# Splitting the shared rows into half-row pieces for applying, storing and loading, with a staggered store and load order

A Trainium2 kernel in raw Bass, reviewed for correctness before it was run.

## The reference

~~~python
import numpy as np
import jax
import jax.numpy as jnp
def _softmax(x, axis=-1):
    return jax.nn.softmax(x, axis=axis)
def _gelu(x):
    return jax.nn.gelu(x, approximate=True)
def _silu(x):
    return jax.nn.silu(x)
def _sigmoid(x):
    return jax.nn.sigmoid(x)
def _layernorm(x, axis=-1, eps=1e-5):
    m = jnp.mean(x, axis=axis, keepdims=True)
    v = jnp.var(x, axis=axis, keepdims=True)
    return (x - m) / jnp.sqrt(v + eps)
def _scatter_add(tgt, idx, src, axis=0):
    return tgt.at[idx].add(src)
def _segment_sum(src, seg, n):
    return jax.ops.segment_sum(src, seg, n)
kernel_name = 'mk_conv_preact_d1_conv_nhwc64_5b561b'
def setup_inputs(seed: int = 0):
    np.random.seed(seed)
    _w = jnp.asarray
    def _rec_inputs():
        import jax
        import jax.numpy as jnp
        _gk = jax.random.key(seed)
        x = -8.268e-05 + 0.9999 * jax.random.normal(jax.random.fold_in(_gk, 1), (16, 224, 224, 64), jnp.float32)
        return x
    x = _rec_inputs()
    def _L0_conv_setup():
        import jax, jax.numpy as jnp
        import numpy as np
        K = 1254
        key = jax.random.key(seed)
        k1, k2 = jax.random.split(key)
        x = jax.random.normal(k1, (16, 224, 224, 64), dtype=jnp.float32)
        gating_kernel = jax.random.normal(k2, (2, 2, 64, 1), dtype=jnp.float32) * 0.05
        return {'x': x, 'gating_kernel': gating_kernel}
    _L0_conv_all = _L0_conv_setup()
    _L0_conv_in = {k: v for k, v in _L0_conv_all.items() if k in ('gating_kernel', )}
    del _L0_conv_all
    return {
        "x": x,
        "L0_conv_gating_kernel": _L0_conv_in["gating_kernel"],
    }
def reference(x, L0_conv_gating_kernel):
    import jax
    import jax.numpy as jnp
    def _L0_conv_ref(x, gating_kernel):
        import jax, jax.numpy as jnp
        import numpy as np
        K = 1254
        B, H, W, C = x.shape
        kh, kw = (gating_kernel.shape[0], gating_kernel.shape[1])
        g = jax.lax.conv_general_dilated(x, gating_kernel, window_strides=(kh, kw), padding='VALID', dimension_numbers=('NHWC', 'HWIO', 'NHWC'))[..., 0]
        Ho, Wo = (g.shape[1], g.shape[2])
        n = Ho * Wo
        flat = g.reshape(B, n)
        values, indices = jax.lax.top_k(flat, K)
        batch_idx = jnp.arange(B)[:, None]
        gate = jnp.zeros((B, n), dtype=x.dtype).at[batch_idx, indices].add(values)
        gate = gate.reshape(B, Ho, Wo)
        gate_full = jnp.broadcast_to(gate[:, :, None, :, None], (B, Ho, kh, Wo, kw)).reshape(B, H, W)
        return x * gate_full[..., None]
    def _gn(v, G=32, eps=1e-5):
        B_, H_, W_, C_ = v.shape
        g = v.reshape(B_, H_, W_, G, C_ // G)
        m = jnp.mean(g, axis=(1, 2, 4), keepdims=True)
        s = jnp.var(g, axis=(1, 2, 4), keepdims=True)
        return ((g - m) / jnp.sqrt(s + eps)).reshape(v.shape)
    def _ln_c(v, eps=1e-6):
        m = jnp.mean(v, axis=-1, keepdims=True)
        s = jnp.var(v, axis=-1, keepdims=True)
        return (v - m) / jnp.sqrt(s + eps)
    def _ln_t(v, eps=1e-5):
        m = jnp.mean(v, axis=-1, keepdims=True)
        s = jnp.var(v, axis=-1, keepdims=True)
        return (v - m) / jnp.sqrt(s + eps)
    def _to_tokens(v):
        B_, H_, W_, C_ = v.shape
        return v.reshape(B_, H_ * W_, C_)
    def _from_tokens(t, like):
        return t.reshape(like.shape)
    x = x + _L0_conv_ref(_gn(x), L0_conv_gating_kernel)
    return x
_drawn_inputs = setup_inputs
def setup_inputs(seed=0):
    import zlib
    import numpy as np
    out = dict(_drawn_inputs(seed))
    spreads = {}
    factors = {}
    for name, (base, spread) in spreads.items():
        noise = np.random.default_rng([zlib.crc32(name.encode()), seed]).standard_normal(out[name].shape)
        drawn = base * np.exp(spread * noise) if base else spread * noise
        out[name] = jnp.asarray(drawn.astype(out[name].dtype))
    for name, factor in factors.items():
        out[name] = (out[name] * factor).astype(out[name].dtype)
    return out
~~~

## The kernel before

This version passed the check below.

~~~python
from contextlib import ExitStack
import numpy as np
import concourse.bass as bass
import concourse.mybir as mybir
F32 = mybir.dt.float32
BF16 = mybir.dt.bfloat16
I32 = mybir.dt.int32
ALU = mybir.AluOpType
ACT = mybir.ActivationFunctionType
AX = mybir.AxisListType
TOP = 1254
GROUPS = 32
EPS = 1e-5
BITS = 32
class Image:
    def __init__(self, half, odd, first=False, last=False):
        self.half, self.odd, self.first, self.last = half, odd, first, last
    def count(self, each, plus):
        return self.half * (2 * each) + (each * self.odd + plus)
    def uses(self, each):
        return self.half * each + each
    @property
    def number(self):
        return self.half * 2 + self.odd
    def next(self):
        return Image(self.half + 1, 0) if self.odd else Image(self.half, 1)
def gating_kernel(nc, x, weights, out):
    IMAGES, HEIGHT, WIDTH, CH = x.shape
    P = 128
    PA, PB = 16, 8
    ROWS = HEIGHT // PA
    CHUNKS = ROWS // 2
    BLOCKS = WIDTH // PB // 2
    STRIP = 2 * CH
    ROW = BLOCKS * STRIP
    GATES = CHUNKS * BLOCKS
    SQ = 32
    QUADS = P // SQ
    TURN = ROW // 2
    TURNS = 4
    IMG_TURNS = CHUNKS * TURNS
    PART = BLOCKS * GROUPS
    NORM = HEIGHT * WIDTH * (CH // GROUPS)
    SHARED = 2
    PRIVATE = ROWS - SHARED
    PAD = 32
    assert P == PA * PB and IMAGES % 2 == 0 and PART <= 512
    VECTOR_ORDER = [6, 2]
    POOL_CHUNKS = [0, 1, 3, 4, 5]
    LAST_VECTOR, LAST_POOL = [6, 2, 4, 5], [0, 1, 3]
    LAST_STORES = [0, 2, 4, 1, 5, 3]
    TABLE_ORDER = [6, 0, 1, 2, 3, 4, 5]
    AT_ONCE = 4
    LATE_TURNS = 7
    EARLY_TURNS = 2
    IN_ROUNDS = IMG_TURNS - LATE_TURNS - EARLY_TURNS
    ROUND_TURN = [None] * BITS
    for n in range(IN_ROUNDS - 1):
        ROUND_TURN[n * (BITS - 1) // (IN_ROUNDS - 1)] = EARLY_TURNS + n
    ROUND_TURN[-1] = IMG_TURNS - LATE_TURNS - 1
    LATE_TABLES = {4: 5, 10: 6}
    ROUND_TABLES, ROUND_PRODUCTS = [], []
    waiting = [("turn", 1, 0), ("turn", 1, 1)]
    for r in range(BITS):
        if r in LATE_TABLES:
            waiting = [("table", LATE_TABLES[r], 0), ("table", LATE_TABLES[r], 1)] + waiting
        at_once = 2 if ROUND_TURN[r] is not None else 1
        ROUND_TABLES.append([w[1:] for w in waiting[:at_once] if w[0] == "table"])
        ROUND_PRODUCTS.append([w[1:] for w in waiting[:at_once] if w[0] == "turn"])
        waiting = waiting[at_once:]
        if ROUND_TURN[r] is not None:
            waiting += [("turn", ROUND_TURN[r], 0), ("turn", ROUND_TURN[r], 1)]
    LAST_PRODUCTS = [w[1:] for w in waiting]
    AFTER_GATES = [21] + ["apply"] * 8 + [22, 23, 24, 25, 26, 27]
    ACT_TABLES_LATE = {0: 2, 5: 3, 10: 4}
    ctx = ExitStack()
    with ctx:
        def sb(name, shape, dt=F32):
            return ctx.enter_context(nc.sbuf_tensor(name, shape, dt))
        def psum(name, shape, dt=F32):
            return ctx.enter_context(nc.psum_tensor(name, shape, dt))
        def sem(name):
            return ctx.enter_context(nc.semaphore(name))
        xbuf = sb("xbuf", [P, 2 * PRIVATE + SHARED, ROW])
        parts = sb("parts", [P, GATES, GROUPS])
        turned = sb("turned", [P, 2, TURN])
        unused = sb("unused", [P, 2, TURN], BF16)
        pool_tables = sb("pool_tables", [P, 2, PART])
        spread = sb("spread", [P, 2, BLOCKS, GROUPS])
        identity = sb("identity", [P, P])
        one = sb("one", [P, 1])
        ones_bf = sb("ones_bf", [P, P], BF16)
        row_before = sb("row_before", [P, PA, PB], BF16)
        band_same = sb("band_same", [P, PA, PB], BF16)
        band_before = sb("band_before", [P, PA, PB], BF16)
        quad_same = sb("quad_same", [P, QUADS])
        combine_w = sb("combine_w", [P, CHUNKS - 1 + P])
        in_group = sb("in_group", [P, GROUPS // 2])
        group_w = sb("group_w", [P, 2, 2, 2, QUADS, GROUPS])
        diagonal = sb("diagonal", [P, SQ])
        w_col = sb("w_col", [P, 2, 2, 2])
        w_group = sb("w_group", [P, GROUPS])
        gate_pad = sb("gate_pad", [P, CHUNKS, PAD])
        gate_t = sb("gate_t", [P, 2 * P])
        sums = sb("sums", [P, 2, 2, ROWS])
        sums2 = sb("sums2", [P, 2, 2])
        own = sb("own", [P, 1])
        group_sums = sb("group_sums", [P, 2, GROUPS])
        stat = sb("stat", [P, 5, GROUPS])
        deviation = sb("deviation", [P, GROUPS])
        shift = sb("shift", [P, 1])
        gates = sb("gates", [P, GATES])
        picked = sb("picked", [P, GATES], BF16)
        equal = sb("equal", [P, GATES], BF16)
        scanned = sb("scanned", [P, GATES], BF16)
        candidate = sb("candidate", [P, 1], I32)
        flip = sb("flip", [P, 1], I32)
        count = sb("count", [P, 1], BF16)
        eq = sb("eq", [P, 3, CHUNKS], BF16)
        eq_rows, eq_cum, eq_before = eq[:, 0], eq[:, 1], eq[:, 2]
        room = sb("room", [P, 1])
        limit = sb("limit", [P, CHUNKS])
        scale_ps = [psum(f"scale_ps{i}", [P, 512]) for i in range(2)]
        offset_ps = [psum(f"offset_ps{i}", [P, 512]) for i in range(2)]
        parts_ps = [psum(f"parts_ps{i}", [P, 512]) for i in range(2)]
        misc_ps = psum("misc_ps", [P, 512])
        sums_ps = misc_ps[:, 0:2 * GROUPS].rearrange("p (s g) -> p s g", s=2)
        total_ps = misc_ps[:, 128:129]
        above_ps = misc_ps[:, 129:130]
        before_ps = misc_ps[:, 136:136 + CHUNKS]
        gate_ps = misc_ps[:, 256:512]
        w_loaded = sem("w_loaded")
        settled = sem("settled")
        loaded = [[sem(f"loaded{o}_{r}") for r in range(ROWS)] for o in range(2)]
        stored = [[sem(f"stored{o}_{r}") for r in range(ROWS)] for o in range(2)]
        const_step = sem("const_step")
        w_ready = sem("w_ready")
        w_summed = sem("w_summed")
        turn_ready = sem("turn_ready")
        turn_done = sem("turn_done")
        part_done = sem("part_done")
        combine_ready = sem("combine_ready")
        combine_done = sem("combine_done")
        combine_read = sem("combine_read")
        norm_ready = sem("norm_ready")
        spread_ready = sem("spread_ready")
        spread_step = sem("spread_step")
        parts_copied = sem("parts_copied")
        sums_ready = sem("sums_ready")
        sums_added = sem("sums_added")
        var_ready = sem("var_ready")
        dev_ready = sem("dev_ready")
        step = sem("step")
        combined = sem("combined")
        count_ready = sem("count_ready")
        total_ready = sem("total_ready")
        ties_ready = sem("ties_ready")
        ties_added = sem("ties_added")
        gate_ready = sem("gate_ready")
        gate_turned = sem("gate_turned")
        gate_copied = sem("gate_copied")
        scale_ready = sem("scale_ready")
        offset_ready = sem("offset_ready")
        vec_scaled = sem("vec_scaled")
        vec_applied = sem("vec_applied")
        tables_copied = sem("tables_copied")
        pool_scaled = sem("pool_scaled")
        pool_applied = sem("pool_applied")
        NV, NP = len(VECTOR_ORDER), len(POOL_CHUNKS)
        LAST = Image(IMAGES // 2 - 1, 1, last=True)
        def vector_chunks(image):
            return LAST_VECTOR if image.last else VECTOR_ORDER
        def pool_chunks(image):
            return LAST_POOL if image.last else POOL_CHUNKS
        def slot(odd, row):
            return ROWS + row if odd and row < PRIVATE else row
        def x_row(odd, row):
            return xbuf[:, slot(odd, row), :]
        DMA_COUNT = 16
        def dram_row(t, image, row):
            v = t[image.number].rearrange("(a t) (b w) c -> a b t (w c)", a=PA, b=PB)
            return v[:, :, row, :]
        def table_bank(image, n):
            return (n + CHUNKS * image.odd) % 2
        def combine_bank(image):
            return (CHUNKS - 1 + CHUNKS * image.odd) % 2
        def run(phase, turns, eng):
            last = IMAGES // 2 - 1
            first = Image(0, 0, True)
            if turns:
                for k in range(IMG_TURNS):
                    turns(first, k)
            phase(first, None, Image(0, 1))
            with eng.Fori(0, last) as t:
                phase(Image(t, 1), Image(t, 0), Image(t + 1, 0))
                phase(Image(t + 1, 0), Image(t, 1), Image(t + 1, 1))
            phase(LAST, Image(last, 0), None)
        block = ctx.enter_context(nc.Block())
        @block.sync
        def _(sp):
            with nc.allow_non_contiguous_dma("256 weights, once"):
                for i in range(QUADS):
                    for kh in range(2):
                        sp.dma_start(w_col[i * SQ:(i + 1) * SQ, kh], weights[kh].rearrange(
                            "kw (h u) o -> u kw (h o)", u=SQ)).then_inc(w_loaded, 16)
            def settle():
                sp.sem_inc(settled, 1)
            def load(image, row):
                sp.dma_start(x_row(image.odd, row), dram_row(x, image, row))\
                  .then_inc(loaded[image.odd][row], DMA_COUNT)
            def store(image, row):
                chunk, second = row // 2, row % 2
                if chunk in pool_chunks(image):
                    sp.wait_ge(pool_applied, image.count(4 * NP, 4 * pool_chunks(image).index(chunk) + 2 * second + 2))
                else:
                    sp.wait_ge(vec_applied, image.count(4 * NV, 4 * vector_chunks(image).index(chunk) + 2 * second + 2))
                settle()
                sp.dma_start(dram_row(out, image, row), x_row(image.odd, row))\
                  .then_inc(stored[image.odd][row], DMA_COUNT)
            def freed(image, row):
                sp.wait_ge(stored[image.odd][row], image.uses(DMA_COUNT))
                settle()
            def phase(image, load1, load2):
                image1 = image.next()
                image2 = image1.next()
                for c, loads, to in [(CHUNKS - 1, load1, image1)] + [(c, load2, image2) for c in
                                                                     (LAST_STORES if image.last else range(CHUNKS - 1))]:
                    rows = [2 * c, 2 * c + 1]
                    for row in rows:
                        store(image, row)
                    for row in rows:
                        if loads:
                            freed(image, row)
                            load(to, row)
            first, second = Image(0, 0, True), Image(0, 1)
            for row in range(ROWS):
                load(first, row)
            for row in range(PRIVATE):
                load(second, row)
            phase(first, True, True)
            last = IMAGES // 2 - 1
            with sp.Fori(0, last - 1) as t:
                phase(Image(t, 1), True, True)
                phase(Image(t + 1, 0), True, True)
            phase(Image(last - 1, 1), True, True)
            phase(Image(last, 0), True, False)
            phase(LAST, False, False)
            for odd in range(2):
                for row in range(ROWS):
                    freed(Image(last, odd), row)
        W_CONSTS = 3 + 2 + 8
        CONSTS = W_CONSTS + 9 + 1 + 4 + 5 + 1
        @block.gpsimd
        def _(pool):
            n = 0
            def done(ins):
                nonlocal n
                n += 1
                ins.then_inc(const_step, 1)
                pool.wait_ge(const_step, n)
            def keep(t, base, step_q, pattern):
                done(nc.gpsimd.affine_select(out=t, in_=t, compare_op=ALU.is_ge, fill=0.0, base=base,
                                             pattern=pattern, channel_multiplier=step_q))
            def one_at_zero(t, base, pattern):
                done(nc.gpsimd.affine_select(out=t, in_=t, compare_op=ALU.not_equal, fill=1.0, base=base,
                                             pattern=pattern, channel_multiplier=1))
            for t, v in ((group_w, 0.0), (quad_same, 1.0), (in_group, 1.0)):
                done(nc.gpsimd.memset(t[:], v))
            keep(quad_same[:, :], 0, 1, [[-SQ, QUADS]])
            keep(quad_same[:, :], SQ - 1, -1, [[SQ, QUADS]])
            for j in range(0, P, 32):
                keep(in_group[j:j + 32, :], 0, 1, [[-2, GROUPS // 2]])
                keep(in_group[j:j + 32, :], 1, -1, [[2, GROUPS // 2]])
            assert n == W_CONSTS, n
            for t, v in ((identity, 0.0), (one, 1.0), (ones_bf, 1.0), (row_before, 1.0), (band_same, 1.0),
                         (band_before, 1.0), (diagonal, 0.0), (gate_pad, 0.0), (combine_w, 0.0)):
                done(nc.gpsimd.memset(t[:], v))
            one_at_zero(identity[:, :], 0, [[-1, P]])
            for j in range(0, P, 32):
                one_at_zero(diagonal[j:j + 32, :], 0, [[-1, SQ]])
            keep(band_same[:], 0, 1, [[-PB, PA], [0, PB]])
            keep(band_same[:], PB - 1, -1, [[PB, PA], [0, PB]])
            keep(row_before[:], 0, 1, [[-PB, PA], [0, PB]])
            keep(row_before[:], -1, -1, [[PB, PA], [1, PB]])
            keep(band_before[:], -1, -1, [[PB, PA], [0, PB]])
            done(nc.gpsimd.memset(gate_pad[:, :, BLOCKS:BLOCKS + 1], 1.0))
            def view(odd, row, w):
                return x_row(odd, row).rearrange("p (n w g t) -> p w n g t", n=BLOCKS, w=2, t=2)[:, w]
            def table(j):
                return pool_tables[:, j, :].rearrange("p (n g) -> p n g", g=GROUPS).unsqueeze(3)\
                    .to_broadcast([P, BLOCKS, GROUPS, 2])
            def phase(image):
                pool.wait_ge(norm_ready, image.count(1, 1))
                if not image.first:
                    pool.wait_ge(offset_ready, image.count(CHUNKS, 0))
                d = diagonal[:, 0:BLOCKS].unsqueeze(2).to_broadcast([P, BLOCKS, GROUPS])
                for j, row in ((0, 1), (1, 3)):
                    ins = nc.gpsimd.tensor_tensor(spread[:, j, :, :], d, stat[:, row:row + 1, :].to_broadcast([P, BLOCKS, GROUPS]),
                                                  ALU.mult)
                ins.then_inc(spread_step, 1)
                pool.wait_ge(spread_step, image.count(1, 1))
                nc.gpsimd.tensor_tensor(spread[:, 0, :, :], spread[:, 0, :, :],
                                        diagonal[:, BLOCKS:BLOCKS + 1].unsqueeze(2).to_broadcast([P, BLOCKS, GROUPS]),
                                        ALU.add).then_inc(spread_ready, 1)
                for k, chunk in enumerate(pool_chunks(image)):
                    for second in (0, 1):
                        row = 2 * chunk + second
                        if not second:
                            pool.wait_ge(tables_copied, image.count(2 * NP, 2 * k + 1))
                        for w in (0, 1):
                            v = view(image.odd, row, w)
                            nc.gpsimd.tensor_tensor(v, v, table(0), ALU.mult).then_inc(pool_scaled, 1)
                        if not second:
                            pool.wait_ge(tables_copied, image.count(2 * NP, 2 * k + 2))
                        for w in (0, 1):
                            v = view(image.odd, row, w)
                            pool.wait_ge(pool_scaled, image.count(4 * NP, 4 * k + 2 * second + w + 1))
                            nc.gpsimd.tensor_tensor(v, v, table(1), ALU.add).then_inc(pool_applied, 1)
            assert n == CONSTS, n
            last = IMAGES // 2 - 1
            with pool.Fori(0, last) as t:
                phase(Image(t, 0))
                phase(Image(t, 1))
            phase(Image(last, 0))
            phase(LAST)
        @block.scalar
        def _(act):
            def turn(image, k):
                y, row, h = turned[:, k % 2, :], k // 2, k % 2
                act.wait_ge(turn_ready, image.count(IMG_TURNS, k + 1))
                if k or not image.first:
                    act.wait_ge(turn_done, image.count(IMG_TURNS, k))
                nc.scalar.activation(unused[:, 0, :], y, ACT.Identity, accum_out=sums[:, 0, h, row:row + 1])
                nc.scalar.activation(unused[:, 1, :], y, ACT.Square,
                                     accum_out=sums[:, 1, h, row:row + 1]).then_inc(turn_done, 1)
                if k % TURNS == 1 and k > 1:
                    copy_parts(image, k // TURNS - 1)
                if k == IMG_TURNS - 1:
                    copy_parts(image, CHUNKS - 1)
            def copy_parts(image, c):
                act.wait_ge(part_done, image.count(IMG_TURNS, TURNS * (c + 1)))
                if c == 0 and not image.first:
                    act.wait_ge(combined, image.count(1, 0))
                nc.scalar.activation(parts[:, c * BLOCKS:(c + 1) * BLOCKS, :],
                                     parts_ps[(c + image.odd * CHUNKS) % 2][:, 0:PART]
                                     .rearrange("p (n g) -> p n g", g=GROUPS),
                                     ACT.Identity).then_inc(parts_copied, 1)
            def pool_tables_copy(image, k):
                n = TABLE_ORDER.index(POOL_CHUNKS[k])
                for ready, ps, j, through in ((scale_ready, scale_ps, 0, pool_scaled),
                                              (offset_ready, offset_ps, 1, pool_applied)):
                    if k or not image.first:
                        act.wait_ge(through, image.count(4 * NP, 4 * k))
                    act.wait_ge(ready, image.count(CHUNKS, n + 1))
                    nc.scalar.activation(pool_tables[:, j, :], ps[table_bank(image, n)][:, 0:PART], ACT.Identity)\
                      .then_inc(tables_copied, 1)
            def phase(image, before, after):
                act.wait_ge(var_ready, image.count(1, 1))
                nc.scalar.activation(deviation[:, :], stat[:, 2, :], ACT.Sqrt).then_inc(dev_ready, 1)
                for k in range(IMG_TURNS - LATE_TURNS):
                    if before and k in ACT_TABLES_LATE:
                        pool_tables_copy(before, ACT_TABLES_LATE[k])
                    if after:
                        turn(after, k)
                for k in range(IMG_TURNS - LATE_TURNS, IMG_TURNS):
                    if k == IMG_TURNS - LATE_TURNS + 1:
                        pool_tables_copy(image, 0)
                    if k == IMG_TURNS - TURNS:
                        pool_tables_copy(image, 1)
                    if after:
                        turn(after, k)
            run(phase, turn, act)
            for k in range(2, len(LAST_POOL)):
                pool_tables_copy(LAST, k)
        @block.tensor
        def _(pe):
            pe.wait_ge(const_step, CONSTS)
            pe.wait_ge(w_ready, 1)
            ones = one[:, 0:1].to_broadcast([P, P])
            for n in range(8):
                w = group_w[:, n // 4, n // 2 % 2, n % 2].rearrange("p i g -> p (i g)")
                mm = nc.tensor.matmul(misc_ps[:, 0:P], ones, w, start=n == 0, stop=n == 7)
            mm.then_inc(w_summed, 1)
            def turn(image, k, halves=(0, 1)):
                chunk, row, h = k // TURNS, k // 2 % 2, k % 2
                if k % TURNS == 0 and (chunk >= 2 or not image.first):
                    pe.wait_ge(parts_copied, image.count(CHUNKS, chunk - 1))
                pe.wait_ge(turn_ready, image.count(IMG_TURNS, k + 1))
                y = turned[:, k % 2, :].rearrange("p (n w v) -> p w n v", w=2, v=SQ)
                for kw in halves:
                    mm = nc.tensor.matmul(parts_ps[(chunk + image.odd * CHUNKS) % 2][:, 0:PART],
                                          group_w[:, row, kw, h].rearrange("p i g -> p (i g)"), y[:, kw],
                                          start=(k % TURNS == 0 and kw == 0), stop=(k % TURNS == TURNS - 1 and kw == 1))
                if 1 in halves:
                    mm.then_inc(part_done, 1)
            def tables(image, n, which=(0, 1)):
                chunk = TABLE_ORDER[n]
                half = chunk // 4
                q = chunk - 3 * half
                for j in which:
                    ready, ps = ((scale_ready, scale_ps), (offset_ready, offset_ps))[j]
                    if n >= 2 or not image.first:
                        prev, ago = TABLE_ORDER[n - 2], 0 if n >= 2 else 1
                        if prev in POOL_CHUNKS:
                            pe.wait_ge(tables_copied, image.count(2 * NP, 2 * POOL_CHUNKS.index(prev) + j + 1 - 2 * NP * ago))
                        else:
                            pe.wait_ge(vec_scaled if j == 0 else vec_applied,
                                       image.count(4 * NV, 4 * VECTOR_ORDER.index(prev) + 4 - 4 * NV * ago))
                    nc.tensor.matmul(ps[table_bank(image, n)][:, 0:PART],
                                     gate_t[q * 32:q * 32 + BLOCKS + 1, half * P:(half + 1) * P],
                                     spread[q * 32:q * 32 + BLOCKS + 1, j, :, :].rearrange("p n g -> p (n g)"),
                                     start=True, stop=True).then_inc(ready, 1)
            def phase(image, before, after):
                pe.wait_ge(sums_ready, image.count(1, 1))
                nc.tensor.matmul(misc_ps[:, 0:2 * GROUPS], ones, group_sums[:, :, :].rearrange("p s g -> p (s g)"),
                                 start=True, stop=True).then_inc(sums_added, 1)
                if before:
                    tables(before, AT_ONCE)
                if after:
                    turn(after, 0)
                pe.wait_ge(combine_ready, image.count(1, 1))
                pe.wait_ge(parts_copied, image.count(CHUNKS, CHUNKS))
                for c in range(CHUNKS):
                    mm = nc.tensor.matmul(parts_ps[combine_bank(image)][:, 0:PART], combine_w[:, CHUNKS - 1 - c:CHUNKS - 1 - c + P],
                                          parts[:, c * BLOCKS:(c + 1) * BLOCKS, :].rearrange("p n v -> p (n v)"),
                                          start=c == 0, stop=c == CHUNKS - 1)
                mm.then_inc(combine_done, 1)
                for r in range(BITS):
                    pe.wait_ge(count_ready, image.count(BITS, r + 1))
                    nc.tensor.matmul(total_ps, ones_bf[:, :], count[:, :], start=True, stop=True)\
                      .then_inc(total_ready, 1)
                    if before:
                        for n, j in ROUND_TABLES[r]:
                            tables(before, n, (j,))
                    if after:
                        for k, kw in ROUND_PRODUCTS[r]:
                            turn(after, k, (kw,))
                pe.wait_ge(ties_ready, image.count(1, 1))
                nc.tensor.matmul(above_ps, ones_bf[:, :], count[:, :], start=True, stop=True)
                flat = "q a b -> q (a b)"
                nc.tensor.matmul(before_ps, row_before[:].rearrange(flat), eq_rows[:, :], start=True, stop=False)
                nc.tensor.matmul(before_ps, band_same[:].rearrange(flat), eq_before[:, :], start=False, stop=False)
                nc.tensor.matmul(before_ps, band_before[:].rearrange(flat),
                                 eq_cum[:, CHUNKS - 1:CHUNKS].to_broadcast([P, CHUNKS]), start=False, stop=True)\
                  .then_inc(ties_added, 1)
                if after:
                    for k, kw in LAST_PRODUCTS:
                        turn(after, k, (kw,))
                pe.wait_ge(gate_ready, image.count(1, 1))
                for h in (0, 1):
                    mm = nc.tensor.transpose(gate_ps[:, h * P:(h + 1) * P],
                                             gate_pad[:, 3 * h:3 * h + 4, :].rearrange("p k n -> p (k n)"), identity[:, :])
                mm.then_inc(gate_turned, 1)
                pe.wait_ge(gate_copied, image.count(1, 1))
                pe.wait_ge(spread_ready, image.count(1, 1))
                tables(image, 0)
                tables(image, 1)
                for k in range(IMG_TURNS - LATE_TURNS, IMG_TURNS):
                    if k in (IMG_TURNS - LATE_TURNS + 2, IMG_TURNS - TURNS):
                        tables(image, 2 if k < IMG_TURNS - TURNS else 3)
                    if after:
                        turn(after, k)
            run(phase, turn, pe)
            for n in range(AT_ONCE, CHUNKS):
                tables(LAST, n)
        @block.vector
        def _(dve):
            dve.wait_ge(w_loaded, 2 * QUADS * 16)
            dve.wait_ge(const_step, W_CONSTS)
            half = [P, QUADS, GROUPS // 2]
            for kh in (0, 1):
                for kw in (0, 1):
                    for h in (0, 1):
                        ins = nc.vector.scalar_tensor_tensor(
                            group_w[:, kh, kw, h, :, h * GROUPS // 2:(h + 1) * GROUPS // 2],
                            quad_same[:, :].unsqueeze(2).to_broadcast(half), w_col[:, kh, kw, h:h + 1],
                            in_group[:, :].unsqueeze(1).to_broadcast(half), ALU.mult, ALU.mult)
            ins.then_inc(w_ready, 1)
            dve.wait_ge(w_summed, 1)
            nc.vector.tensor_copy(w_group[:, :], misc_ps[:, 0:GROUPS])
            dve.wait_ge(const_step, CONSTS)
            def turn(image, k):
                row, h = k // 2, k % 2
                if h == 0:
                    dve.wait_ge(loaded[image.odd][row], image.uses(DMA_COUNT))
                if k >= 2 or not image.first:
                    dve.wait_ge(turn_done, image.count(IMG_TURNS, k - 1))
                    dve.wait_ge(part_done, image.count(IMG_TURNS, k - 1))
                src = x_row(image.odd, row).rearrange("p (m h u) -> p h m u", h=2, u=SQ)[:, h]
                dst = turned[:, k % 2, :].rearrange("p (m v) -> p m v", v=SQ)
                nc.vector.transpose(dst, src).then_inc(turn_ready, 1)
            def bulk(image, n):
                chunk = vector_chunks(image)[n]
                k = TABLE_ORDER.index(chunk)
                def view(second, w):
                    return x_row(image.odd, 2 * chunk + second).rearrange("p (n w g t) -> p w n g t", n=BLOCKS, w=2, t=2)[:, w]
                def table(ps):
                    return ps[table_bank(image, k)][:, 0:PART].rearrange("p (n g) -> p n g", g=GROUPS).unsqueeze(3)\
                        .to_broadcast([P, BLOCKS, GROUPS, 2])
                for second in (0, 1):
                    if not second:
                        dve.wait_ge(scale_ready, image.count(CHUNKS, k + 1))
                    for w in (0, 1):
                        v = view(second, w)
                        nc.vector.tensor_tensor(v, v, table(scale_ps), ALU.mult).then_inc(vec_scaled, 1)
                        yield
                    if not second:
                        dve.wait_ge(offset_ready, image.count(CHUNKS, k + 1))
                    for w in (0, 1):
                        v = view(second, w)
                        dve.wait_ge(vec_scaled, image.count(4 * NV, 4 * n + 2 * second + w + 1))
                        nc.vector.tensor_tensor(v, v, table(offset_ps), ALU.add).then_inc(vec_applied, 1)
                        yield
            def phase(image, before, after):
                steps = 0
                def chain(ins):
                    nonlocal steps
                    steps += 1
                    ins.then_inc(step, 1)
                    dve.wait_ge(step, image.count(STEPS, steps))
                def rows(t):
                    return t[:, :].rearrange("p (k n) -> p k n", n=BLOCKS)
                late = bulk(before, NV - 1) if before else iter(())
                dve.wait_ge(turn_done, image.count(IMG_TURNS, IMG_TURNS))
                chain(nc.vector.tensor_reduce(sums2[:], sums[:], AX.X, ALU.add))
                nc.vector.tensor_tensor(group_sums[:, :, :].rearrange("p s (h g) -> p s h g", h=2),
                                        in_group[:, :].unsqueeze(1).unsqueeze(1).to_broadcast([P, 2, 2, GROUPS // 2]),
                                        sums2[:].unsqueeze(3).to_broadcast([P, 2, 2, GROUPS // 2]), ALU.mult)\
                  .then_inc(sums_ready, 1)
                if after:
                    turn(after, 0)
                dve.wait_ge(sums_added, image.count(1, 1))
                chain(nc.vector.tensor_scalar(stat[:, 0:2, :], sums_ps, 1.0 / NORM, None, ALU.mult))
                chain(nc.vector.tensor_tensor(stat[:, 3, :], stat[:, 0, :], stat[:, 0, :], ALU.mult))
                chain(nc.vector.tensor_tensor(stat[:, 4, :], stat[:, 1, :], stat[:, 3, :], ALU.subtract))
                nc.vector.tensor_scalar(stat[:, 2, :], stat[:, 4, :], 0.0, EPS, ALU.max, ALU.add).then_inc(var_ready, 1)
                if after:
                    turn(after, 1)
                dve.wait_ge(dev_ready, image.count(1, 1))
                chain(nc.vector.reciprocal(stat[:, 1, :], deviation[:, :]))
                chain(nc.vector.tensor_tensor(stat[:, 3, :], stat[:, 1, :], stat[:, 1, :], ALU.mult))
                chain(nc.vector.tensor_tensor(stat[:, 4, :], stat[:, 3, :], stat[:, 2, :], ALU.mult))
                chain(nc.vector.tensor_scalar(stat[:, 4, :], stat[:, 4, :], -0.5, 1.5, ALU.mult, ALU.add))
                chain(nc.vector.tensor_tensor(stat[:, 1, :], stat[:, 1, :], stat[:, 4, :], ALU.mult))
                chain(nc.vector.scalar_tensor_tensor(stat[:, 4, :], stat[:, 1, :], 1.0, diagonal[:, :], ALU.mult,
                                                     ALU.mult, accum_out=own[:, :]))
                nc.vector.tensor_scalar(combine_w[:, CHUNKS - 1:CHUNKS - 1 + P:SQ], quad_same[:, :], own[:, 0:1], None, ALU.mult)\
                  .then_inc(combine_ready, 1)
                nc.vector.scalar_tensor_tensor(stat[:, 3, :], stat[:, 0, :], -1.0, stat[:, 1, :], ALU.mult, ALU.mult)\
                  .then_inc(norm_ready, 1)
                dve.wait_ge(norm_ready, image.count(1, 1))
                chain(nc.vector.scalar_tensor_tensor(stat[:, 4, :], stat[:, 3, :], 1.0, w_group[:, :], ALU.mult,
                                                     ALU.mult, accum_out=shift[:, :]))
                for _ in range(6):
                    next(late, None)
                dve.wait_ge(combine_done, image.count(1, 1))
                nc.vector.transpose(parts[:, 0:BLOCKS, :], parts_ps[combine_bank(image)][:, 0:PART].rearrange("p (n v) -> p n v", v=SQ))\
                  .then_inc(combine_read, 1)
                dve.wait_ge(combine_read, image.count(1, 1))
                nc.vector.tensor_scalar(rows(gates), parts[:, 0:BLOCKS, 0:CHUNKS].rearrange("p n k -> p k n"),
                                        shift[:, 0:1], None, ALU.add).then_inc(combined, 1)
                dve.wait_ge(combined, image.count(1, 1))
                chain(nc.vector.memset(candidate[:, :], 0))
                for r in range(BITS):
                    nc.vector.tensor_scalar(picked[:, :], gates[:, :], candidate[:, 0:1].bitcast(F32), None, ALU.is_ge,
                                            ALU.add, accum_out=count[:, :]).then_inc(count_ready, 1)
                    if ROUND_TURN[r] is None:
                        next(late, None)
                    elif after:
                        turn(after, ROUND_TURN[r])
                    dve.wait_ge(total_ready, image.count(BITS, r + 1))
                    chain(nc.vector.tensor_scalar(flip[:, :], total_ps, float(TOP), float(2 ** (31 - r)) if r else -1.0,
                                                  ALU.is_lt, ALU.mult))
                    next_bit = 2 ** (30 - r) if r < BITS - 1 else 0
                    chain(nc.vector.scalar_tensor_tensor(candidate[:, :], candidate[:, :], next_bit, flip[:, :],
                                                         ALU.bitwise_xor, ALU.bitwise_xor))
                kth = candidate[:, 0:1].bitcast(F32)
                nc.vector.tensor_scalar(picked[:, :], gates[:, :], kth, None, ALU.is_gt, ALU.add, accum_out=count[:, :])
                chain(nc.vector.tensor_scalar(equal[:, :], gates[:, :], kth, None, ALU.is_equal))
                with nc.allow_low_precision("counts up to BLOCKS are exact in bfloat16"):
                    chain(nc.vector.tensor_reduce(eq_rows[:, :], rows(equal), AX.X, ALU.add))
                chain(nc.vector.tensor_tensor_scan(eq_cum[:, :], eq_rows[:, :], eq_rows[:, :], 0.0, ALU.add, ALU.max))
                nc.vector.tensor_tensor(eq_before[:, :], eq_cum[:, :], eq_rows[:, :], ALU.subtract).then_inc(ties_ready, 1)
                nc.vector.tensor_tensor_scan(scanned[:, :], equal[:, :], equal[:, :], 0.0, ALU.add, ALU.max)
                dve.wait_ge(ties_added, image.count(1, 1))
                chain(nc.vector.tensor_scalar(room[:, :], above_ps, -1.0, float(TOP), ALU.mult, ALU.add))
                chain(nc.vector.tensor_tensor(limit[:, :], before_ps, eq_before[:, :], ALU.subtract))
                chain(nc.vector.tensor_scalar(limit[:, :], limit[:, :], -1.0, room[:, 0:1], ALU.mult, ALU.add))
                chain(nc.vector.tensor_tensor(rows(scanned), rows(scanned),
                                              limit[:, :].unsqueeze(2).to_broadcast([P, CHUNKS, BLOCKS]), ALU.is_le))
                chain(nc.vector.tensor_tensor(equal[:, :], equal[:, :], scanned[:, :], ALU.mult))
                chain(nc.vector.tensor_tensor(picked[:, :], picked[:, :], equal[:, :], ALU.add))
                nc.vector.tensor_tensor(gate_pad[:, 0:CHUNKS, 0:BLOCKS], rows(gates), rows(picked), ALU.mult)\
                  .then_inc(gate_ready, 1)
                dve.wait_ge(gate_turned, image.count(1, 1))
                nc.vector.tensor_copy(gate_t[:, :], gate_ps).then_inc(gate_copied, 1)
                first = bulk(image, 0)
                for what in AFTER_GATES:
                    if what == "apply":
                        next(first)
                    elif after:
                        turn(after, what)
                assert steps == STEPS, steps
            STEPS = 21 + 2 * BITS
            run(phase, turn, dve)
            for n in range(1, len(LAST_VECTOR)):
                for _ in bulk(LAST, n):
                    pass
def kernel(**inputs):
    import concourse.bacc as bacc
    from concourse.bass_utils import run_bass_kernel_spmd
    nc = bacc.Bacc("TRN2", target_bir_lowering=False, num_devices=1,
                    dynamic_dma_scratch_size=1024)
    arrays, args = {}, []
    for name in ("x", "L0_conv_gating_kernel"):
        a = np.ascontiguousarray(inputs[name])
        arrays[name] = a
        args.append(nc.dram_tensor(name, a.shape, mybir.dt.from_np(a.dtype), kind="ExternalInput").ap())
    args.append(nc.dram_tensor("out", arrays["x"].shape, F32, kind="ExternalOutput").ap())
    gating_kernel(nc, *args)
    return run_bass_kernel_spmd(nc, [arrays], core_ids=[0]).results[0]["out"]
~~~

## The change

Rows 12 and 13 share one SBUF slot between consecutive images, so the next image's last turns wait until those rows have been applied, stored and reloaded. The change cuts each shared row into two halves of seven blocks, each with its own load and store semaphores. VectorE finishes a half at a time, and the sync engine stores a half while later halves are still being applied. Each reload is issued two pieces behind its store, so that apply, store and load overlap.

~~~diff
--- before.py
+++ after.py
@@ -70,9 +70,9 @@
         waiting = waiting[at_once:]
         if ROUND_TURN[r] is not None:
             waiting += [("turn", ROUND_TURN[r], 0), ("turn", ROUND_TURN[r], 1)]
     LAST_PRODUCTS = [w[1:] for w in waiting]
-    AFTER_GATES = [21] + ["apply"] * 8 + [22, 23, 24, 25, 26, 27]
+    AFTER_GATES = [21] + ["apply"] * 4 * 4 + [22, 23, 24, 25, 26, 27]
     ACT_TABLES_LATE = {0: 2, 5: 3, 10: 4}
     ctx = ExitStack()
     with ctx:
         def sb(name, shape, dt=F32):
@@ -80,8 +80,13 @@
         def psum(name, shape, dt=F32):
             return ctx.enter_context(nc.psum_tensor(name, shape, dt))
         def sem(name):
             return ctx.enter_context(nc.semaphore(name))
+        def parts_of(row):
+            return (0, 1) if row >= PRIVATE else (0,)
+        def blocks_of(row, part):
+            each = BLOCKS // len(parts_of(row))
+            return slice(part * each, (part + 1) * each)
         xbuf = sb("xbuf", [P, 2 * PRIVATE + SHARED, ROW])
         parts = sb("parts", [P, GATES, GROUPS])
         turned = sb("turned", [P, 2, TURN])
         unused = sb("unused", [P, 2, TURN], BF16)
@@ -130,10 +135,10 @@
         before_ps = misc_ps[:, 136:136 + CHUNKS]
         gate_ps = misc_ps[:, 256:512]
         w_loaded = sem("w_loaded")
         settled = sem("settled")
-        loaded = [[sem(f"loaded{o}_{r}") for r in range(ROWS)] for o in range(2)]
-        stored = [[sem(f"stored{o}_{r}") for r in range(ROWS)] for o in range(2)]
+        loaded = [[[sem(f"loaded{o}_{r}_{p}") for p in parts_of(r)] for r in range(ROWS)] for o in range(2)]
+        stored = [[[sem(f"stored{o}_{r}_{p}") for p in parts_of(r)] for r in range(ROWS)] for o in range(2)]
         const_step = sem("const_step")
         w_ready = sem("w_ready")
         w_summed = sem("w_summed")
         turn_ready = sem("turn_ready")
@@ -176,11 +181,21 @@
             return ROWS + row if odd and row < PRIVATE else row
         def x_row(odd, row):
             return xbuf[:, slot(odd, row), :]
         DMA_COUNT = 16
-        def dram_row(t, image, row):
+        def in_dram(t, image, row, part):
             v = t[image.number].rearrange("(a t) (b w) c -> a b t (w c)", a=PA, b=PB)
-            return v[:, :, row, :]
+            blocks = blocks_of(row, part)
+            return v[:, :, row, blocks.start * STRIP:blocks.stop * STRIP]
+        def in_sbuf(odd, row, part):
+            blocks = blocks_of(row, part)
+            return x_row(odd, row)[:, blocks.start * STRIP:blocks.stop * STRIP]
+        def pieces(chunk):
+            return [(row, part) for row in (2 * chunk, 2 * chunk + 1) for part in parts_of(row)]
+        def applied_before(chunks, chunk):
+            return sum(2 * len(pieces(c)) for c in chunks[:chunks.index(chunk)])
+        VEC_COUNT = sum(2 * len(pieces(c)) for c in VECTOR_ORDER)
+        POOL_COUNT = sum(2 * len(pieces(c)) for c in POOL_CHUNKS)
         def table_bank(image, n):
             return (n + CHUNKS * image.odd) % 2
         def combine_bank(image):
             return (CHUNKS - 1 + CHUNKS * image.odd) % 2
@@ -204,40 +219,48 @@
                         sp.dma_start(w_col[i * SQ:(i + 1) * SQ, kh], weights[kh].rearrange(
                             "kw (h u) o -> u kw (h o)", u=SQ)).then_inc(w_loaded, 16)
             def settle():
                 sp.sem_inc(settled, 1)
-            def load(image, row):
-                sp.dma_start(x_row(image.odd, row), dram_row(x, image, row))\
-                  .then_inc(loaded[image.odd][row], DMA_COUNT)
-            def store(image, row):
-                chunk, second = row // 2, row % 2
+            def load(image, row, part):
+                sp.dma_start(in_sbuf(image.odd, row, part), in_dram(x, image, row, part))\
+                  .then_inc(loaded[image.odd][row][part], DMA_COUNT)
+            def store(image, row, part):
+                chunk = row // 2
+                done = 2 * pieces(chunk).index((row, part)) + 2
                 if chunk in pool_chunks(image):
-                    sp.wait_ge(pool_applied, image.count(4 * NP, 4 * pool_chunks(image).index(chunk) + 2 * second + 2))
+                    sp.wait_ge(pool_applied, image.count(POOL_COUNT, applied_before(pool_chunks(image), chunk) + done))
                 else:
-                    sp.wait_ge(vec_applied, image.count(4 * NV, 4 * vector_chunks(image).index(chunk) + 2 * second + 2))
+                    sp.wait_ge(vec_applied, image.count(VEC_COUNT, applied_before(vector_chunks(image), chunk) + done))
                 settle()
-                sp.dma_start(dram_row(out, image, row), x_row(image.odd, row))\
-                  .then_inc(stored[image.odd][row], DMA_COUNT)
-            def freed(image, row):
-                sp.wait_ge(stored[image.odd][row], image.uses(DMA_COUNT))
+                sp.dma_start(in_dram(out, image, row, part), in_sbuf(image.odd, row, part))\
+                  .then_inc(stored[image.odd][row][part], DMA_COUNT)
+            def freed(image, row, part):
+                sp.wait_ge(stored[image.odd][row][part], image.uses(DMA_COUNT))
                 settle()
             def phase(image, load1, load2):
                 image1 = image.next()
                 image2 = image1.next()
-                for c, loads, to in [(CHUNKS - 1, load1, image1)] + [(c, load2, image2) for c in
-                                                                     (LAST_STORES if image.last else range(CHUNKS - 1))]:
-                    rows = [2 * c, 2 * c + 1]
-                    for row in rows:
-                        store(image, row)
-                    for row in rows:
-                        if loads:
-                            freed(image, row)
-                            load(to, row)
+                shared = pieces(CHUNKS - 1)
+                for n in range(len(shared) + 2):
+                    if n >= 2 and load1:
+                        freed(image, *shared[n - 2])
+                        load(image1, *shared[n - 2])
+                    if n < len(shared):
+                        store(image, *shared[n])
+                for c in LAST_STORES if image.last else range(CHUNKS - 1):
+                    for piece in pieces(c):
+                        store(image, *piece)
+                    if load2:
+                        for piece in pieces(c):
+                            freed(image, *piece)
+                            load(image2, *piece)
             first, second = Image(0, 0, True), Image(0, 1)
-            for row in range(ROWS):
-                load(first, row)
-            for row in range(PRIVATE):
-                load(second, row)
+            for c in range(CHUNKS):
+                for piece in pieces(c):
+                    load(first, *piece)
+            for c in range(CHUNKS - 1):
+                for piece in pieces(c):
+                    load(second, *piece)
             phase(first, True, True)
             last = IMAGES // 2 - 1
             with sp.Fori(0, last - 1) as t:
                 phase(Image(t, 1), True, True)
@@ -245,10 +268,11 @@
             phase(Image(last - 1, 1), True, True)
             phase(Image(last, 0), True, False)
             phase(LAST, False, False)
             for odd in range(2):
-                for row in range(ROWS):
-                    freed(Image(last, odd), row)
+                for c in range(CHUNKS):
+                    for piece in pieces(c):
+                        freed(Image(last, odd), *piece)
         W_CONSTS = 3 + 2 + 8
         CONSTS = W_CONSTS + 9 + 1 + 4 + 5 + 1
         @block.gpsimd
         def _(pool):
@@ -403,10 +427,11 @@
                         prev, ago = TABLE_ORDER[n - 2], 0 if n >= 2 else 1
                         if prev in POOL_CHUNKS:
                             pe.wait_ge(tables_copied, image.count(2 * NP, 2 * POOL_CHUNKS.index(prev) + j + 1 - 2 * NP * ago))
                         else:
+                            done = applied_before(VECTOR_ORDER, prev) + 2 * len(pieces(prev))
                             pe.wait_ge(vec_scaled if j == 0 else vec_applied,
-                                       image.count(4 * NV, 4 * VECTOR_ORDER.index(prev) + 4 - 4 * NV * ago))
+                                       image.count(VEC_COUNT, done - VEC_COUNT * ago))
                     nc.tensor.matmul(ps[table_bank(image, n)][:, 0:PART],
                                      gate_t[q * 32:q * 32 + BLOCKS + 1, half * P:(half + 1) * P],
                                      spread[q * 32:q * 32 + BLOCKS + 1, j, :, :].rearrange("p n g -> p (n g)"),
                                      start=True, stop=True).then_inc(ready, 1)
@@ -481,9 +506,10 @@
             dve.wait_ge(const_step, CONSTS)
             def turn(image, k):
                 row, h = k // 2, k % 2
                 if h == 0:
-                    dve.wait_ge(loaded[image.odd][row], image.uses(DMA_COUNT))
+                    for part in parts_of(row):
+                        dve.wait_ge(loaded[image.odd][row][part], image.uses(DMA_COUNT))
                 if k >= 2 or not image.first:
                     dve.wait_ge(turn_done, image.count(IMG_TURNS, k - 1))
                     dve.wait_ge(part_done, image.count(IMG_TURNS, k - 1))
                 src = x_row(image.odd, row).rearrange("p (m h u) -> p h m u", h=2, u=SQ)[:, h]
@@ -491,26 +517,28 @@
                 nc.vector.transpose(dst, src).then_inc(turn_ready, 1)
             def bulk(image, n):
                 chunk = vector_chunks(image)[n]
                 k = TABLE_ORDER.index(chunk)
-                def view(second, w):
-                    return x_row(image.odd, 2 * chunk + second).rearrange("p (n w g t) -> p w n g t", n=BLOCKS, w=2, t=2)[:, w]
-                def table(ps):
-                    return ps[table_bank(image, k)][:, 0:PART].rearrange("p (n g) -> p n g", g=GROUPS).unsqueeze(3)\
-                        .to_broadcast([P, BLOCKS, GROUPS, 2])
-                for second in (0, 1):
-                    if not second:
+                count = applied_before(vector_chunks(image), chunk)
+                def view(row, w, blocks):
+                    return x_row(image.odd, row).rearrange("p (n w g t) -> p w n g t", n=BLOCKS, w=2, t=2)[:, w, blocks]
+                def table(ps, blocks):
+                    t = ps[table_bank(image, k)][:, 0:PART].rearrange("p (n g) -> p n g", g=GROUPS)[:, blocks]
+                    return t.unsqueeze(3).to_broadcast([P, blocks.stop - blocks.start, GROUPS, 2])
+                for m, (row, part) in enumerate(pieces(chunk)):
+                    blocks = blocks_of(row, part)
+                    if m == 0:
                         dve.wait_ge(scale_ready, image.count(CHUNKS, k + 1))
                     for w in (0, 1):
-                        v = view(second, w)
-                        nc.vector.tensor_tensor(v, v, table(scale_ps), ALU.mult).then_inc(vec_scaled, 1)
+                        v = view(row, w, blocks)
+                        nc.vector.tensor_tensor(v, v, table(scale_ps, blocks), ALU.mult).then_inc(vec_scaled, 1)
                         yield
-                    if not second:
+                    if m == 0:
                         dve.wait_ge(offset_ready, image.count(CHUNKS, k + 1))
                     for w in (0, 1):
-                        v = view(second, w)
-                        dve.wait_ge(vec_scaled, image.count(4 * NV, 4 * n + 2 * second + w + 1))
-                        nc.vector.tensor_tensor(v, v, table(offset_ps), ALU.add).then_inc(vec_applied, 1)
+                        v = view(row, w, blocks)
+                        dve.wait_ge(vec_scaled, image.count(VEC_COUNT, count + 2 * m + w + 1))
+                        nc.vector.tensor_tensor(v, v, table(offset_ps, blocks), ALU.add).then_inc(vec_applied, 1)
                         yield
             def phase(image, before, after):
                 steps = 0
                 def chain(ins):
~~~

## The check

The check is the build for the chip, then a run in the instruction-level simulator with its race detector on. The run must end, and the outputs must be finite and agree with the reference within bounds. The ways it can end:

A. it passes
B. a data race: two accesses to the same memory (SBUF, PSUM or DRAM) that nothing orders, a PSUM bank conflict among them
C. a semaphore race: a wait that different increments can meet, or an increment or clear that is not ordered with a wait and can change what the wait sees
D. deadlock or hang: instructions wait on each other for ever, whether the build finds the cycle, the simulator stops, or the run times out
E. NaN or inf turns up in an output or on the way
F. wrong values: finite, but they differ from the reference by more than the check allows
G. a read of memory that was never written or still holds another tile's data, or an access out of bounds
H. the build refuses the kernel: no space, an operand or instruction that the hardware rules do not allow, or a check of the builder such as low-precision accumulation
I. the chip stops the program with an error

## The review, before the run

Constants: `ROWS` 14, `PRIVATE` 12, `BLOCKS` 14, `STRIP` 128, `ROW` 1792. `parts_of` gives two parts for rows 12 and 13 only. `blocks_of` then gives blocks 0:7 and 7:14, which are elements 0:896 and 896:1792. `pieces(6)` has four entries and every other chunk has two.

**VectorE counts.** In `bulk`, chunk 6 yields 4 pieces × 4 = 16 times, and `["apply"] * 4 * 4` pulls exactly 16. Chunk 6 adds 8 to each of `vec_scaled` and `vec_applied`, and chunk 2 adds 4. That makes `VEC_COUNT` 8 + 4 = 12 per image. `late` is still chunk 2 with 8 yields: six before `combine_done`, two in the rounds without a turn (r = 2 and 4). The wait `count + 2 * m + w + 1` names exactly the multiply that wrote the same view, because both multiplies of a piece come before its adds. For the last image the offsets of [6, 2, 4, 5] are 0, 8, 12 and 16. No later image depends on its larger total.

**Sync waits.** `done = 2 * index + 2`, so the chunk 6 pieces wait for `vec_applied` offsets 2, 4, 6 and 8, and chunk 2 waits for 10 and 12. `POOL_COUNT` is 20, equal to the `4 * NP` still used on GpSimd, and the offsets 4k + 2 and 4k + 4 match.

**PSUM tables.** `tables(image, 2)` reuses the bank of chunk 6 and waits for 8. Table 5 reuses the bank of chunk 2 and waits for 12. All four pieces have therefore read `scale_ps` or `offset_ps` before PE overwrites that bank. The half-table slice `[:, blocks]` is [P, 7, 32], broadcast to [P, 7, 32, 2], which matches the data view.

**Shared slot reuse.** This deserves the least trust. The order is store 0, store 1, free and load 0, store 2, free and load 1, store 3, free and load 2, free and load 3. Each load follows `freed` on its own `stored[odd][row][part]`, and that store waited for the adds of that half. While half 0 is reloaded, VectorE may be working on another half. The w views of part 0 end at 6·128 + 128 = 896, and part 1 starts at 896, so the bytes are disjoint. GpSimd never touches chunk 6. The next image's `turn` at k = 24 and k = 26 waits for both parts before transposing.

**DMA semaphores.** Each part has its own semaphore with increment 16, and `uses(16)` counts images of one parity. The Trainium skill's DMA page warns against two transfers in flight on one semaphore. Here the next store on a semaphore follows `freed`. The next load on it follows a store that depends on VectorE having passed the earlier load wait. The closing loop waits for every piece of both parities.

**Deadlock.** VectorE runs turn 21, then 16 applies, then turn 22. PE issues tables 0 and 1 and turns 21 and 22 before table 2, so the applies never need a table that PE has not issued. The sync engine needs the chunk 6 adds before the shared loads, and all of these precede turn 24. With `load1` false the loop only stores. The order of chunks 0 to 5 is unchanged.

**DMA shapes.** The DRAM side is [16, 8, 896] with steps 200704, 1792 and 1; the SBUF side is [128, 896]. The earlier full-row transfers also paired a three-dimensional DRAM view with a two-dimensional tile. Now b no longer merges with the inner run, but runs are still 3584 contiguous bytes. Part 0 and part 1 stores interleave in `out` without overlap.

**Build.** About 99 semaphores are used, eight more than before, against the 256 the skill's overview gives; some are reserved. SBUF and PSUM sizes are unchanged. The local `count` in `bulk` shadows the tensor only inside `bulk`, which does not use the tensor.

**Numerics and initialisation.** The arithmetic per element is the same, and the two parts cover the whole row.

The remaining doubt is tool behaviour on the half-row DMA pattern, and a missed ordering in the staggered reload.

A 88%, B 4%, C 2%, D 2%, E 0.5%, F 1%, G 0.5%, H 1.5%, I 0.5%.

Forecast: A.

## The result

The version passed the check.

## Why

The check passed for this version, and the version before it passed too. No run with a part left out is shown, so the reasons below come from the code; each slip described is not run.

**Apply count.** `AFTER_GATES` must pull `bulk(image, 0)` exactly to its end. Chunk 6 now has four pieces, and each piece yields four times, so `["apply"] * 4 * 4` matches at 16. With the old 8, only the pieces of row 12 would be applied. The store of row 13 would then wait for a `vec_applied` value that comes late or never. The rows the next image needs at its turns 24 to 27 would not be loaded, which points to a hang.

**Per-image totals.** Chunk 6 adds 8 to `vec_applied` and chunk 2 adds 4, so `VEC_COUNT` is 12. Three readers had to move together: `store`, the multiply-to-add wait in `bulk`, and the bank wait in `tables`. All three use `applied_before` and `pieces`. Had PE kept `4 * NV`, which is 8, its waits for later images would be met too early. It could then overwrite `scale_ps` or `offset_ps` while VectorE still read them, at least in the last image, where no turns of a following image hold PE back. GpSimd and ScalarE keep `4 * NP`, which is 20 and equals `POOL_COUNT`, because no Pool chunk holds a split row.

**Last image.** VectorE takes chunks 6, 2, 4 and 5 there, at offsets 0, 8, 12 and 16. `tables` still uses `VECTOR_ORDER`, but both orders begin with 6 and 2, so the waits for 8 and 12 stay right.

**Shared slot.** Rows 12 and 13 occupy the same bytes for both parities. For each half the order is VectorE add, `vec_applied`, store, `stored[odd][row][part]`, then load. The loop issues store 0, store 1, load 0, store 2, load 1, store 3, load 2, load 3, with `freed(image, *shared[n - 2])` in front of each load. Part 0 ends at element 896 and part 1 begins there, for the data views as well as for the DMA slices. A reload of one half therefore shares no bytes with an add on the other. With `freed`, a load cannot overwrite bytes that the store is still reading.

**Load completion.** `turn` loops over `parts_of(row)` before the first transpose of a row. Waiting for part 0 alone would let the transpose read the second half before its load had landed.

**DMA semaphores.** Each half has its own pair, so `image.uses(DMA_COUNT)` stays 16 per use. One semaphore for both halves would allow increments of one transfer to stand in for the other's.

**Progress.** The 16 applies need only table 0, which PE issues before its turn 21. PE asks for table 2 after turn 22, and VectorE issues turn 22 after all the applies. These waits form no cycle.

The evidence does not say whether the split saves time, nor how close the check came to its bounds.

## On a chip

The pass does not show that the staggered stores and reloads overlap usefully on a chip, nor that its timing exposes no ordering the simulator missed. By the code, each wait on a `loaded` or `stored` semaphore is for a multiple of 16, a full 16 for each use. The Trainium skill's page "DMA: Bandwidth & Descriptors" says that only the full count means all data has landed; no chip run is shown.

## The review in hindsight

The forecast was right. The deciding step was to recount from real values: 16 yields against 16 "apply" entries, 8 + 4 = 12 for `VEC_COUNT`, and 20 for `POOL_COUNT` against the unchanged `4 * NP`. It then checked the last image's different order and the PE waits of 8 and 12, where a constant left over from the old scheme would have shown.

It named the shared slot as the place of least trust. It closed that place with the per-half `freed` wait and the boundary at element 896.

The forecast left 12% to other letters, chiefly for the half-row DMA pattern and the staggered reload. The ordering part of that doubt was already answered by the lines it quoted, since every reload follows `freed` on the semaphore of the store that read the same bytes. The build's acceptance of the new DMA pattern could not be read off the kernel alone, so some doubt there was fair. No real flaw in the reasoning shows.

## What to carry to other kernels

When a unit of work is split, recount every semaphore total that the unit feeds, and find every engine that waits on it, in each image order the kernel uses. Derive those totals from one helper, as `applied_before` and `pieces` do here, so that producer and waiters are less likely to drift apart; literals that remain, such as `["apply"] * 4 * 4` and `4 * NP`, still have to be recounted. For a buffer reused in parts, check that parts whose transfers are in flight together and are waited for separately each have their own completion semaphore, that reloads are ordered after that part's store, and that a reader of the whole waits for all the parts.
